# A change to a kernel

A Trainium2 kernel in raw Bass. Each change is traced through the code before it is run; then its result is given, and at the end why.

## The inputs

From the reference program:

~~~python
kernel_name = 'mk_conv_attn_hybrid_d2_conv_nhwc128_8b78d5'
~~~

The reference program's inputs, by name, type and shape:

~~~text
x: float32 [4, 32, 128, 128]
L0_conv_key_w: float32 [1, 16, 16, 9, 2]
L0_conv_key_skip_w: float32 [1, 16]
L0_conv_key_skip_b: float32 [16]
L0_conv_query_w: float32 [1, 16, 16, 9, 2]
L0_conv_query_skip_w: float32 [1, 16]
L0_conv_query_skip_b: float32 [16]
L0_conv_value_w: float32 [1, 16, 16, 9, 2]
L0_conv_value_skip_w: float32 [1, 16]
L0_conv_value_skip_b: float32 [16]
L0_conv_proj_w: float32 [16, 1, 32, 17, 2]
L0_conv_proj_skip_w: float32 [16, 1]
L0_conv_proj_skip_b: float32 [1]
L0_conv_norm1_g: float32 [1]
L0_conv_norm1_b: float32 [1]
L0_conv_attn_norm_g: float32 [1]
L0_conv_attn_norm_b: float32 [1]
L0_conv_norm2_g: float32 [1]
L0_conv_norm2_b: float32 [1]
L0_conv_mixer_w1: float32 [1, 1, 32, 17, 2]
L0_conv_mixer_skip_w1: float32 [1, 1]
L0_conv_mixer_skip_b1: float32 [1]
L0_conv_mixer_norm_g1: float32 [1]
L0_conv_mixer_norm_b1: float32 [1]
L0_conv_mixer_w2: float32 [1, 1, 32, 17, 2]
L0_conv_mixer_skip_w2: float32 [1, 1]
L0_conv_mixer_skip_b2: float32 [1]
L0_conv_mixer_norm_g2: float32 [1]
L0_conv_mixer_norm_b2: float32 [1]
L0_conv_mixer_out_g: float32 [1]
L0_conv_mixer_out_b: float32 [1]
L1_attn_rotation_params: float32 [16384]
L1_attn_entangle_params: float32 [16384]
L1_attn_Wq: float32 [128, 128]
L1_attn_Wk: float32 [128, 128]
L1_attn_Wv: float32 [128, 128]
L1_ffn_router_w: float32 [128, 8]
L1_ffn_router_b: float32 [8]
L1_ffn_expert_w: float32 [8, 128, 128]
L1_ffn_expert_b: float32 [8, 128]
~~~

## The kernel

This version passes the check below. Parts that the changes do not touch are left out, as marked.

~~~python
from contextlib import ExitStack
import numpy as np
import concourse.bass as bass
from concourse import mybir
F32 = mybir.dt.float32
F32R = mybir.dt.float32r
F16 = mybir.dt.float16
ALU = mybir.AluOpType
ACT = mybir.ActivationFunctionType
AX = mybir.AxisListType
P = 128
NB, NT, NH, NW = 4, 32, 128, 128
NI = NB * NT
HEADS = 16
# ... lines 15 to 23 left out
GRP = 4
# ... lines 25 to 33 left out
D = 128
# ... lines 35 to 38 left out
EXPERTS = 8
SCALARS = ['L0_conv_norm1_g', 'L0_conv_norm1_b', 'L0_conv_attn_norm_g', 'L0_conv_attn_norm_b',
# ... lines 41 to 44 left out
def tables():
# ... lines 46 to 55 left out
    low = np.zeros((ROWS, K17))
# ... lines 57 to 59 left out
    low[0, 0] = 1
# ... lines 61 to 73 left out
    house = np.eye(P) - 2.0 / (axis @ axis) * np.outer(axis, axis)
    house[:, P - 1] = 0.0
    pick = np.zeros((P, 2))
# ... lines 77 to 95 left out
class Chain:
    def __init__(self, eng, sem):
        self.eng, self.sem, self.n, self.off = eng, sem, 0, 0
    def step(self, ins):
        ins.then_inc(self.sem, 1)
        self.n += 1
        self.eng.wait_ge(self.sem, self.off + self.n)
    def enter(self, it, per):
        self.before, self.per = self.n, per
        self.off = it * per
    def leave(self, count):
        assert self.n - self.before == self.per, (self.n - self.before, self.per)
        self.n = self.before + self.per * count
        self.off = 0
# ... lines 110 to 112 left out
def over(ap, axis, n):
    shape = list(ap.shape)
    return ap.unsqueeze(axis).to_broadcast(shape[:axis] + [n] + shape[axis:])
def semaphores(nc, held, stage, names):
    made = {n: nc.alloc_semaphore(f"{stage}_{n}") for n in names.split()}
    held.extend(made.values())
    return Names(made)
def memory(nc, ctx, where):
    m = Views()
    def sb(scope, name, shape, dtype=F32):
# ... lines 123 to 126 left out
    m.ident = keep[:, 0:P]
    m.tie = keep[:, slice(*where['tie'])].rearrange("p (i j) -> p i j", i=EXPERTS)
    m.house = keep[:, slice(*where['house'])]
    m.pick = keep[:, slice(*where['pick'])]
# ... lines 131 to 135 left out
    m.gram = small[:, 176:208]
    m.pair = [ctx.enter_context(nc.psum_tensor(f"banks_{i}", [P, 1024], F32))[:, :] for i in range(4)]
    m.ps = [m.pair[i // 2][:, i % 2 * 512:i % 2 * 512 + 512] for i in range(8)]
    shared = sb(ctx, "row_stats_and_image_stage", [P, 2 * GRP * NW])
    m.st = shared[:, 0:6 * NI].rearrange("p (t s) -> p t s", s=6)
    with ExitStack() as l0:
# ... lines 142 to 149 left out
        m.rows, m.cols, m.batch, m.low, m.var = tab('rows', FM), tab('cols', FM), tab('batch'), tab('low'), tab('var')
# ... lines 151 to 169 left out
        m.turned = r[:, :]
# ... lines 171 to 181 left out
        norms = sb(l0, "norms", [P, 160])
        m.norms = [norms[:, 32 * i:32 * i + 32] for i in range(5)]
# ... lines 184 to 225 left out
    m.fk = sb(late, "token_factors", [P, 4, NI])
# ... lines 227 to 233 left out
        m.vH = sb(l1, "tokens_high", [P, 2, KT, D], F16)
        m.vL = sb(l1, "tokens_low", [P, 2, KT, D], F16)
        m.kH = sb(l1, "keys_high", [P, 2, SEQ], F16)
        m.kL = sb(l1, "keys_low", [P, 2, SEQ], F16)
# ... lines 238 to 246 left out
        m.centred = sb(l1, "centred", [P, 2, 4, D])
        m.mapH = sb(l1, "maps_high", [P, 2 * D], F16)
        m.mapL = sb(l1, "maps_low", [P, 2 * D], F16)
        m.gH = sb(l1, "form_high", [P, D], F16)
        m.gL = sb(l1, "form_low", [P, D], F16)
        m.wvH = sb(l1, "value_map_high", [P, D + 2], F16)
        m.wvL = sb(l1, "value_map_low", [P, D + 2], F16)
        m.identH = sb(l1, "identity_half", [P, P], F16)
        m.rowH = sb(l1, "norm_rows_high", [QW // P, 4, P], F16)
        m.rowL = sb(l1, "norm_rows_low", [QW // P, 4, P], F16)
        m.kb = sb(l1, "key_bias", [P, 2, KT])
        m.sumqk = sb(l1, "sums_of_squares", [P, 4, 2, QW // P])
        m.squares = sb(l1, "squares", [P, 2, 4 * D])
        m.rden = sb(l1, "reciprocals", [P, 8])
        m.fs = sb(l1, "scales", [P, 4])
        weights = sb(l1, "maps_and_expert_weights", [P, 18 * D])
        m.raw = weights[:, 0:5 * D].rearrange("p (k d) -> p k d", k=5)
        m.rawT = weights[:, 5 * D:10 * D].rearrange("p (k d) -> p k d", k=5)
        m.both = weights[:, 10 * D:13 * D]
        m.housed = weights[:, 13 * D:16 * D]
        m.housedT = weights[:, 16 * D:18 * D]
        m.w8 = weights[:, 0:EXPERTS * D + EXPERTS]
        m.bias = weights[:, EXPERTS * D + EXPERTS:2 * (EXPERTS * D + EXPERTS)]
        m.ones = sb(l1, "ones", [P, P])
        m.dump = sb(l1, "dump", [P, D])
        m.size = sb(l1, "sizes", [P, 12])
        m.root = sb(l1, "roots", [P, 8])
# ... lines 274 to 288 left out
def stage_tokens(nc, held, m, ins, const):
# ... lines 290 to 295 left out
    cols = ins['x'].rearrange("b t h w -> h (b t) w")
# ... lines 297 to 302 left out
    inside, mean, var, rstd, _ = m.norms
# ... lines 304 to 309 left out
    with nc.Block() as block:
        @block.sync
        def _(sp):
            for g in range(NG):
                if g >= SLOTS:
                    sp.wait_ge(s.first, g - SLOTS + 1)
                sp.dma_start(m.slots[:, g % SLOTS], cols[:, g * GRP:g * GRP + GRP, :]).then_inc(slot[g % SLOTS], 16)
                if g % 3 == 2 and g < 24:
                    r = slice(g // 3 * R, g // 3 * R + R)
                    sp.dma_start(m.a[:, r, :], x[:, r, :]).then_inc(arrived[g // 6], 16)
# ... lines 320 to 338 left out
        def _(act):
            def scalar(i):
                src = ins[SCALARS[i]]
                if len(src.shape) == 2:
                    src = src.rearrange("a b -> (a b)")
# ... lines 344 to 526 left out
    c.step(vec.scalar_tensor_tensor(out=im[:, 0:K17], in0=sc, scalar=-1.0, in1=cs, op0=ALU.mult, op1=ALU.subtract))
def effective_weights(vec, c, m, work):
# ... lines 529 to 542 left out
    for cpt, half in ((0, wre), (1, wim)):
        vec.tensor_copy(m.fewW[:, cpt, 0:36].rearrange("p (j i) -> p j i", j=4), over(half[:, 0:9, 0], 1, 4))
        vec.tensor_copy(m.fewW[:, cpt, 36:FEW], half[:, 0, 0:1].to_broadcast([64, 3]))
        pick = m.lowW[:, cpt].rearrange("p (a r k) -> p a r k", a=2, r=8)
        vec.tensor_copy(pick[:, 0], half[:, 0:8, 1:9])
        vec.tensor_copy(pick[:, 1], half[:, 18:26, 1:9])
def stage_modes(nc, held, m):
# ... lines 550 to 554 left out
    with nc.Block() as block:
        @block.vector
        def _(vec):
# ... lines 558 to 586 left out
            for part in (0, 1):
                v = m.modes[:, part].rearrange("p (r k) -> p r k", r=ROWS)
                pick = m.lowX[:, part].rearrange("p (a r k) -> p a r k", a=2, r=8)
# ... lines 590 to 649 left out
        def _(pool):
            f = m.ft.rearrange("p (a x) (b y) -> p a x b y", a=2, b=2)
            for x in (0, 1):
                pool.tensor_copy(m.feat0[:, K17 * x:K17 * x + K17, :].rearrange("p x (b y) -> p x b y", b=2),
                                 f[:, x, 0:K17, :, 0:K17])
# ... lines 655 to 674 left out
        def _(act):
            for r, cs in enumerate(hbanks):
                act.wait_ge(s.turned, r + 1)
                act.copy(m.gramT[:, cs[0]:cs[-1] + 1, :].rearrange("p c t -> p (c t)"),
                         m.ps[r % NBK][:, 0:P * len(cs)]).then_inc(s.copied, 1)
            n = len(hbanks)
            for u, rows in enumerate((P, FEW)):
                act.wait_ge(s.turned, n + u + 1)
                act.copy(m.modesT[0:rows, u].rearrange("p c t -> p (c t)"), m.ps[(n + u) % NBK][0:rows, 0:2 * P])\
                    .then_inc(s.copied, 1)
# ... lines 685 to 692 left out
def stage_scores(nc, held, m):
# ... lines 694 to 697 left out
    with nc.Block() as block:
# ... lines 699 to 702 left out
        def _(vec):
# ... lines 704 to 711 left out
            gram = over(m.gram, 1, HEADS)
# ... lines 713 to 740 left out
        def _(pool):
            pool.wait_ge(s.done, 1)
            pool.memset(m.probT, 0.0).then_inc(s.cleared, 1)
            pool.memset(m.mixT, 0.0).then_inc(s.cleared, 1)
        @block.scalar
        def _(act):
            for h in range(SPLIT):
                ins = act.activation(m.prod[:, 2, h, :], m.modesT[:, 0, 1, :], ACT.Copy, scale=m.aA[:, 0, h:h + 1])
            ins.then_inc(ready[2], 1)
            for h in range(HEADS):
                ins = act.activation(m.prod[:, 3, h, :], m.modesT[:, 0, 0, :], ACT.Copy, scale=m.aA[:, 2, h:h + 1])
            ins.then_inc(ready[3], 1)
            act.activation(m.col[:, 14:15], m.col[:, 0:1], ACT.Exp)
            act.wait_ge(s.sub, 1)
            act.activation(m.expo, m.score, ACT.Exp).then_inc(s.exp, 1)
        @block.tensor
        def _(pe):
            for j in (0, 1, 4, 2, 3):
                pe.wait_ge(ready[j], 2 if j == 2 else 1)
                for b in range(NB):
                    q = slice(NT * b, NT * b + NT)
                    if j == 4:
                        pe.matmul(m.ps[0][q, :], m.modesT[0:FEW, 1, 1, q], m.few[0:FEW, :, q], start=False, stop=False)
                    else:
                        mm = pe.matmul(m.ps[0][q, :], m.modesT[:, 0, j // 2, q], m.prod[:, j, :, q], start=(j == 0), stop=(j == 3))
            mm.then_inc(s.done, 1)
            pe.wait_ge(s.mixc, 1)
            pe.matmul(m.ps[6][:, 0:P], m.spreadc, m.mixT, start=True, stop=False)
            pe.matmul(m.ps[6][:, 0:P], m.unity[0:1, :], m.row8, start=False, stop=True).then_inc(s.mixed, 1)
def stage_mix(nc, held, m, mix):
# ... lines 771 to 776 left out
    with nc.Block() as block:
# ... lines 778 to 811 left out
        def _(act):
# ... lines 813 to 829 left out
            for k, (m0, n) in enumerate(MT):
                act.wait_ge(s.turned, k + 1)
                src = m.ps[k % 3][:, 0:2 * P].rearrange("p (c n) -> p c n", c=2)[:, :, 0:n]
                act.copy(m.modes[:, :, m0:m0 + n], src).then_inc(s.copied, 1)
        @block.sync
        def _(sp):
            for q in range(4):
                sp.wait_ge(s.added, NCH)
                sp.dma_start(mix[:, 32 * q:32 * q + 32, :], m.a[:, 32 * q:32 * q + 32, :]).then_inc(s.stored, 16)
            sp.wait_ge(s.stored, 64)
        @block.vector
        def _(vec):
# ... lines 842 to 849 left out
            for i, (k, q) in enumerate(steps):
# ... lines 851 to 853 left out
                for j, part, u in ((1, 1, w.ui), (0, 0, w.ur), (2, 0, w.ui)):
                    src = m.ps[2 * (i % 3) + part][0:n, :].rearrange("p (h t) -> p h t", h=4)
                    ins = vec.tensor_tensor(m.zprod[i % 4][0:n, j], src, over(u[0:n, k, 4 * q:4 * q + 4], 2, P), ALU.mult)
# ... lines 857 to 866 left out
        def _(pool):
            for i, (k, q) in enumerate(steps):
                n = MT[k][1]
                pool.wait_ge(s.used, i + 1)
                pool.wait_ge(s.scaled, i + 1)
                if q == 0:
                    reached(pool, s.reduced, k - 1)
                re, im = (m.zsum[k % 2][0:n, part, :, 4 * q:4 * q + 4].rearrange("p t h -> p h t") for part in (0, 1))
                z = m.zprod[i % 4]
                pool.tensor_tensor(re, z[0:n, 0], z[0:n, 1], ALU.subtract)
                pool.tensor_tensor(im, z[0:n, 2], z[0:n, 3], ALU.add).then_inc(s.summed, 1)
# ... lines 878 to 884 left out
    return vec.scalar_tensor_tensor(out=g[:, 0, :, 1], in0=ip, scalar=-1.0, in1=im_, op0=ALU.mult, op1=ALU.subtract)
# ... lines 886 to 903 left out
def stage_inverse(nc, held, m, kind, mix=None, ins=None):
# ... lines 905 to 917 left out
    def turned(r):
        n = len(COEF_BANKS[r])
        return m.ps[2 + r % 6][0:FM, 0:n * P].rearrange("p (t x) -> p t x", x=n)
# ... lines 921 to 963 left out
    with nc.Block() as block:
# ... lines 965 to 986 left out
        def _(pool):
            if kind == 'proj':
                first_mixer(pool)
            if kind == 'mix1':
                for b in range(len(sets)):
                    q = sets[b][0]
                    pool.wait_ge(arrived[q % 4], 16 * (q // 4 + 1))
                    pool.wait_ge(s.affine, b + 1)
                    pool.tensor_tensor(images(m.b, b), images(m.b, b), images(m.a, b), ALU.add).then_inc(s.added, 1)
                    pool.wait_ge(s.added, b + 1)
                    pool.wait_ge(s.ready, b + 1)
                    pool.tensor_copy(images(m.a, b), m.ust[:, b % 2, 0:width(b)]).then_inc(s.saved, 1)
            if kind == 'mix2':
                for b in range(len(sets)):
                    pool.wait_ge(s.lin, b + 1)
                    pool.tensor_tensor(images(m.b, b), images(m.b, b), images(m.a, b), ALU.add).then_inc(s.partly, 1)
# ... lines 1003 to 1060 left out
        def _(act):
# ... lines 1062 to 1075 left out
            def affine(b):
                q, j, gs = sets[b]
                store, k = (m.b, 0) if kind == 'mix1' else (m.a, 6)
                for i in range(len(gs)):
                    img = 12 * q + j + 3 * i
# ... lines 1081 to 1116 left out
        def _(vec):
# ... lines 1118 to 1128 left out
            def linear(b):
# ... lines 1130 to 1132 left out
                for i in range(len(gs)):
                    img = 12 * q + j + 3 * i
# ... lines 1135 to 1137 left out
            def statistics(b):
                vec.wait_ge(s.used, b + 1)
                q, j, gs = sets[b]
                for i in range(len(gs)):
                    img = 12 * q + j + 3 * i
                    vec.bn_stats((m.st if kind == 'mix2' else m.stat)[:, img, :], m.b[:, img, :])
            def gelu_statistics(b):
                vec.wait_ge(s.ready, b + 1)
                q, j, gs = sets[b]
                for i in range(len(gs)):
                    img = 12 * q + j + 3 * i
# ... lines 1149 to 1205 left out
def stage_factors(nc, held, m):
    s = semaphores(nc, held, "factors", "v ones sums summed added rooted row column scale")
    half = m.spare[:, 128:2176]
    ones, total, mean, var = m.spare[:, 0:P], half[:, 0:128], half[:, 128:256], half[:, 256:384]
    root, root2, t = half[:, 384:512], half[:, 512:640], half[:, 640:768]
# ... lines 1211 to 1215 left out
    var0, a2c, size, root0, fac = (m.col[:, 16 + j:17 + j] for j in range(5))
# ... lines 1217 to 1220 left out
        def _(pe):
            pe.wait_ge(s.ones, 1)
            for i, src in enumerate([total, t]):
                pe.wait_ge(s.sums, i + 1)
                pe.matmul(m.ps[i][:, 0:P], ones, src, start=True, stop=True).then_inc(s.summed, 1)
            pe.wait_ge(s.row, 1)
            pe.matmul(m.ps[2][:, 0:1], a2[0:1, :], ones[0:1, 0:1], start=True, stop=True).then_inc(s.column, 1)
        @block.scalar
        def _(act):
            act.wait_ge(s.added, 1)
            act.activation(root, root, ACT.Sqrt).then_inc(s.rooted, 1)
            act.wait_ge(s.added, 2)
            act.activation(root2, t, ACT.Sqrt).then_inc(s.rooted, 1)
            act.wait_ge(s.scale, 1)
            act.activation(root0, size, ACT.Sqrt).then_inc(s.rooted, 1)
# ... lines 1236 to 1287 left out
def stage_mixer(nc, held, m):
# ... lines 1289 to 1292 left out
    ones = m.unity
# ... lines 1294 to 1296 left out
    mean_g, var_g, var2, root2, cov, edge, gain, vm, root, lam = (m.col[:, 10 + j:11 + j] for j in range(10))
# ... lines 1298 to 1302 left out
    with nc.Block() as block:
        @block.tensor
        def _(pe):
            for r, (lo, hi) in enumerate(rounds):
                for xf in range(lo, hi):
                    at = m.ps[r][:, (xf - lo) * 2 * FM:(xf - lo) * 2 * FM + 2 * FM]
                    pe.matmul(at, m.half17H[:, :, xf], m.dft17P, start=True, stop=False)
                    mm = pe.matmul(at[:, 0:FM], m.half17L[:, :, xf], m.dft17P[:, 0], start=False, stop=True)
                mm.then_inc(s.second, 1)
                if r == 0:
                    pe.wait_ge(s.sums, 1)
                    pe.matmul(m.ps[5][:, 0:P], ones, total, start=True, stop=True)
                    pe.matmul(m.ps[6][:, 0:1], total, ones[:, 0:1], start=True, stop=True).then_inc(s.summed, 1)
            pe.wait_ge(s.sums, 2)
            pe.matmul(m.ps[6][:, 1:2], t, ones[:, 0:1], start=True, stop=True).then_inc(s.summed, 1)
            pe.wait_ge(s.spread, 1)
            pe.matmul(m.ps[7][:, 0:2 * P], ones, diag.rearrange("p c t -> p (c t)"), start=True, stop=True).then_inc(s.rows, 1)
        @block.scalar
        def _(act):
            act.activation(m.col[:, 31:32], m.unity[:, 0:1], ACT.Sqrt)
            for r, (lo, hi) in enumerate(rounds):
                act.wait_ge(s.second, r + 1)
                act.activation(m.feat[:, lo:hi, :], pieces(r, lo, hi)[:, :, 0], ACT.Copy, scale=2.0 ** -10).then_inc(s.evicted, 1)
            act.wait_ge(s.added, 1)
            act.activation(root2, root2, ACT.Sqrt).then_inc(s.rooted, 1)
            act.wait_ge(s.added, 2)
            act.activation(root, root, ACT.Sqrt).then_inc(s.rooted, 1)
        @block.vector
        def _(vec):
# ... lines 1332 to 1379 left out
            vec.tensor_scalar(root, vm, 0.0, EPS, ALU.max, ALU.add).then_inc(s.added, 1)
            vec.wait_ge(s.rooted, 2)
# ... lines 1382 to 1390 left out
            vec.tensor_scalar(diag[:, 1], m.ident, con, None, ALU.mult).then_inc(s.spread, 1)
# ... lines 1392 to 1396 left out
def row_factors(vec, c, st, fac, factor, rooted):
    mean, dev, t, q = (fac[:, i, :] for i in range(4))
    vec.tensor_tensor(t, st[:, :, 1], st[:, :, 4], ALU.add)
    c.step(vec.tensor_tensor(dev, st[:, :, 1], st[:, :, 4], ALU.subtract))
    vec.tensor_scalar(mean, t, 0.5, None, ALU.mult)
    c.step(vec.tensor_scalar(dev, dev, 0.5, None, ALU.mult))
    c.step(vec.tensor_tensor(dev, dev, dev, ALU.mult))
    c.step(vec.tensor_tensor(q, st[:, :, 2], st[:, :, 5], ALU.add))
    c.step(vec.scalar_tensor_tensor(out=dev, in0=q, scalar=1.0 / D, in1=dev, op0=ALU.mult, op1=ALU.add))
    vec.tensor_scalar(dev, dev, EPS, None, ALU.add).then_inc(factor, 1)
    vec.wait_ge(rooted, 1)
    c.step(vec.reciprocal(dev, dev))
def row_variance(vec, c, m, part, factor):
    mean, dev, t, q = (m.fac[:, i, part] for i in range(4))
    st = m.st[:, part, :]
# ... lines 1412 to 1418 left out
    c.step(vec.tensor_tensor(q, st[:, :, 2], st[:, :, 5], ALU.add))
    yield
    c.step(vec.scalar_tensor_tensor(out=dev, in0=q, scalar=1.0 / D, in1=dev, op0=ALU.mult, op1=ALU.add))
    vec.tensor_scalar(dev, dev, EPS, None, ALU.add).then_inc(factor, 1)
    yield
    c.step(vec.tensor_tensor(t, m.b[:, part, D - 1], mean, ALU.subtract))
    c.step(vec.scalar_tensor_tensor(out=mean, in0=t, scalar=-TILT, in1=mean, op0=ALU.mult, op1=ALU.add))
    yield
def row_shift(vec, c, m, part, factor):
# ... lines 1428 to 1526 stand in the diff
STEPS = CHUNKS * KT
LEAD = 3
DEEP = 3
PERQ = QW // P
TILT = 1.0 / (float(D) ** 0.5 - 1.0)
# ... lines 1532 to 1545 left out
def side_uses():
    order = [('turn', 0, 0), ('turn', 0, 1)] + [('norm', 0, i) for i in range(4)]
    order += [('query', 0, 0), ('norms', 0), ('query', 0, 1), ('turn', 1, 0), ('turn', 1, 1)]
    placed = [(norm_at(n, i), ('norm', n, i)) for n in range(1, CHUNKS) for i in range(4)]
    placed += [(turn_at(n, low), ('turn', n, low)) for n in range(2, CHUNKS) for low in (0, 1)]
    placed += [(norms_at(n), ('norms', n)) for n in range(1, CHUNKS)]
    placed += [(query_at(c, h), ('query', c, h)) for c in range(1, CHUNKS) for h in (0, 1)]
    placed += [(result_at(c, j), ('result', c, j)) for c in range(CHUNKS) for j in range(3)]
    placed += [(WEIGHTS_AT[i], ('weights', i)) for i in range(5)]
    order += [key for _, key in sorted(placed, key=lambda p: p[0])]
# ... lines 1556 to 1564 stand in the diff
    def side(key):
        i, n = use[key]
        return m.ps[6 + i], full[i], free[i], n
    def begin(pe, key):
        bank, _, freed, n = side(key)
# ... lines 1570 to 1572 left out
    def arrive(eng, key):
        bank, filled, _, n = side(key)
        eng.wait_ge(filled, n + 1)
        return bank
    def key_part(n):
        return slice(n % QN * QW, n % QN * QW + QW)
    with nc.Block() as block:
        @block.tensor
        def _(pe):
            def scores(t):
# ... lines 1583 to 1585 left out
                if k == 0:
                    pe.wait_ge(s.query_low, 2 * c + 2)
# ... lines 1588 to 1597 left out
            def values(t):
# ... lines 1599 to 1604 left out
                for i, (value, weight) in enumerate(((m.vH, m.wH), (m.vL, m.wH), (m.vH, m.wL))):
                    if i == 2:
                        pe.wait_ge(s.low, t + 1)
                    for h in (0, 1):
                        mm = pe.matmul(m.ps[4 + h], value[:, par, k, :], weight[:, t % DEEP, 512 * h:512 * h + 512],
# ... lines 1610 to 1618 stand in the diff
                    mm = pe.transpose(bank[:, j * P:j * P + P], src[:, n // QN % 2, n % QN * PERQ + j, :], m.identH[:, :])
                mm.then_inc(full[use['turn', n, low][0]], 1)
            def norm(n, i):
                if i == 0:
                    pe.wait_ge(s.turned, 4 * n + 4)
                bank = begin(pe, ('norm', n, i))
                par = n // QN % 2
# ... lines 1626 to 1630 left out
                mm.then_inc(full[use['norm', n, i][0]], 1)
            def norms(n):
                pe.wait_ge(s.reduced, 4 * (n + 1))
                bank = begin(pe, ('norms', n))
                pe.transpose(bank[0:PERQ, 0:P], m.sumqk[:, n % 4, 0, :], m.ident).then_inc(full[use['norms', n][0]], 1)
            def query(c, h):
# ... lines 1637 to 1642 left out
                mm.then_inc(full[use['query', c, h][0]], 1)
            def result(c, j):
# ... lines 1645 to 1650 left out
                mm.then_inc(full[use['result', c, j][0]], 1)
            def weights(i):
                bank = begin(pe, ('weights', i))
                if i == 0:
                    pe.wait_ge(f.loaded, 32)
# ... lines 1656 to 1659 left out
                elif i == 3:
                    pe.wait_ge(f.squared, 1)
# ... lines 1662 to 1665 left out
                mm.then_inc(full[use['weights', i][0]], 1)
            def turn_next(t):
                pe.wait_ge(f.normed, t + 1)
                reached(pe, f.low, t - 1)
                for j in range(GRP):
                    mm = pe.transpose(m.ps[t % 2][:, j * P:j * P + P], m.ln[:, t % 4, j, :], m.ident)
                mm.then_inc(f.turned, 1)
            def logit_next(t):
                pe.wait_ge(f.low, t + 1)
                for j in range(GRP):
                    at = (t * GRP + j) * 2 * EXPERTS
                    part, cols = m.ps[2][:, at:at + 2 * EXPERTS], slice(EC, EC + 2 * EXPERTS)
                    pe.matmul(part, m.lnH[:, t, j, :], m.w8H[:, cols], start=True, stop=False)
# ... lines 1679 to 1686 stand in the diff
            norms(0)
            query(0, 1)
            turn(1, 0)
            turn(1, 1)
            for t in range(LEAD):
# ... lines 1692 to 1731 left out
        def _(act):
            def square(n, i):
                bank = arrive(act, ('norm', n, i))
                if 4 * n + i >= 2:
                    act.wait_ge(s.reduced, 4 * n + i - 1)
                act.activation(m.squares[:, i % 2, :], bank, ACT.Square).then_inc(s.squared, 1)
                act.wait_ge(s.squared, 4 * n + i + 1)
                act.sem_inc(free[use['norm', n, i][0]], 1)
# ... lines 1740 to 1744 left out
            def normed_next(t):
                for j in range(GRP):
                    img = t * GRP + j
                    e = act.activation(m.ln[:, t % 4, j, 0:D - 1], m.b[:, img, 0:D - 1], ACT.Identity,
                                       scale=m.fac[:, 1, img:img + 1], bias=m.fac[:, 2, img:img + 1])
                e.then_inc(f.normed, 1)
# ... lines 1751 to 1757 stand in the diff
                c, k = divmod(t, KT)
                act.wait_ge(s.scored, t + 1)
                if c % QN == 0 and k % PERQ == 0:
                    act.wait_ge(s.key_bias, c + k // PERQ + 1)
                act.activation(m.inner[:, t % 2, :], m.pair[t % 2], ACT.Exp, scale=m.fs[:, 1:2],
                               bias=m.kb[:, c // QN % 2, k:k + 1]).then_inc(s.inner, 1)
# ... lines 1764 to 1776 left out
            act.wait_ge(f.factor, 1)
            act.activation(m.fac[:, 1, 0:NI - PERQ], m.fac[:, 1, 0:NI - PERQ], ACT.Sqrt).then_inc(f.rooted, 1)
            leave(CHUNKS - 1)
            act.wait_ge(f.factor, 2)
            act.wait_ge(f.ones, 1)
# ... lines 1782 to 1787 left out
            act.wait_ge(f.factor, 4)
            act.activation(m.fac[:, 1, LAST], m.fac[:, 1, LAST], ACT.Sqrt).then_inc(f.rooted, 1)
# ... lines 1790 to 1793 left out
        def _(vec):
            def turned(n, low, i):
                if n >= 2 * QN and low == 0 and i == 0:
                    vec.wait_ge(s.scored, KT * QN * (n // QN - 1))
                bank = arrive(vec, ('turn', n, low)).bitcast(F16)
                at = n % QN * QW + 512 * i
                vec.tensor_copy((m.kL if low else m.kH)[:, n // QN % 2, at:at + 512], bank[:, 512 * i:512 * i + 512])\
                    .then_inc(s.turned, 1)
                if i == 1:
                    vec.wait_ge(s.turned, 4 * n + 2 * low + 2)
                    vec.sem_inc(free[use['turn', n, low][0]], 1)
            def reduce(n, i):
                vec.wait_ge(s.squared, 4 * n + i + 1)
                vec.tensor_reduce(m.sumqk[:, n % 4, :, 2 * i:2 * i + 2].rearrange("p x t -> p t x"),
                                  m.squares[:, i % 2, :].rearrange("p (t x d) -> p t x d", t=2, x=2), AX.X, ALU.add)\
                    .then_inc(s.reduced, 1)
            def norms(n):
# ... lines 1811 to 1820 left out
                vec.sem_inc(free[use['norms', n][0]], 1)
            def query_high(c, h):
# ... lines 1823 to 1825 left out
            def query_low(c, h):
# ... lines 1827 to 1839 left out
            def inverse(c, j):
# ... lines 1841 to 1845 left out
            def result(c, n):
                j, i = n // 3, n % 3
                bank = side(('result', c, j))[0]
                img = c * PERQ + n
                vec.wait_ge(s.inverse, 6 * c + 2 * j + 2)
                vec.scalar_tensor_tensor(out=m.b[:, img, :], in0=bank[:, 130 * i:130 * i + D], scalar=m.rden[:, i:i + 1],
                                         in1=m.b[:, img, :], op0=ALU.mult, op1=ALU.add).then_inc(s.done, 1)
                if n == tiles(j)[-1]:
                    vec.wait_ge(s.done, img + 1)
                    vec.sem_inc(free[use['result', c, j][0]], 1)
            def statistics(c, n):
                img = c * PERQ + n
                vec.wait_ge(s.done, img + 1)
                return vec.bn_stats(m.st[:, img, :], m.b[:, img, :])
            def weights(i):
# ... lines 1861 to 1870 left out
                vec.sem_inc(free[use['weights', i][0]], 1)
            def largest(i):
# ... lines 1873 to 1878 left out
                else:
# ... lines 1880 to 1882 left out
                    vec.tensor_tensor(m.wsize[:, 0:1], m.wsize[:, 0:1], m.wsize[:, 1:2], ALU.max).then_inc(f.squared, 1)
            def split_weights(i):
# ... lines 1885 to 1891 left out
                else:
                    part = slice(512 * (i - 1), 512 * i)
                    e = vec.scalar_tensor_tensor(out=m.w8L[:, part], in0=m.w8[:, part], scalar=up, in1=m.w8H[:, part],
                                                 op0=ALU.mult, op1=ALU.subtract)
                    if i == 2:
                        e.then_inc(f.weights, 1)
# ... lines 1898 to 1913 stand in the diff
            for h in (0, 1):
                query_high(0, h)
                query_low(0, h)
            for low in (0, 1):
# ... lines 1918 to 1975 left out
            vec.wait_ge(f.rooted, 1)
# ... lines 1977 to 1996 left out
            vec.wait_ge(f.rooted, 2)
# ... lines 1998 to 2001 left out
        def _(pool):
            done = 0
            def after(e):
# ... lines 2005 to 2007 left out
                pool.wait_ge(s.pool_v, done)
            def prepare(n, i):
                if n >= 2 * QN and i == 0:
                    pool.wait_ge(s.valued, KT * QN * (n // QN - 1))
                par, g = n // QN % 2, i // 4
                img, tile = n * PERQ + 4 * g, n % QN * PERQ + 4 * g
                cols = slice(0, D - 1)
                x, t = m.b[:, img:img + 4, cols], m.centred[:, g, :, cols]
                high, low = m.vH[:, par, tile:tile + 4, cols], m.vL[:, par, tile:tile + 4, cols]
                if i % 4 == 0:
                    after(pool.tensor_tensor(t, x, over(m.fk[:, 0, img:img + 4], 2, D - 1), ALU.subtract))
                elif i % 4 == 1:
                    after(pool.tensor_tensor(t, t, over(m.fk[:, 1, img:img + 4], 2, D - 1), ALU.mult))
                elif i % 4 == 2:
# ... lines 2022 to 2028 stand in the diff
                    _, filled, _, u = side(('result', c - 1, 2))
                    pool.wait_ge(filled, u + 1)
                if i % 2 == 0:
                    pool.wait_ge((s.left_a, s.left_b)[h], c + 1)
# ... lines 2033 to 2042 stand in the diff
            for c in range(1, CHUNKS):
                for k in range(KT):
                    if c == CHUNKS - 1 and k == 4:
                        pool.wait_ge(s.low, c * KT + k + 1)
                        pool.memset(m.ln[:, :, :, D - 1:D], 1.0).then_inc(f.ones, 1)
                    if k < 4:
                        pool.wait_ge(s.low, c * KT + k + 1)
                        split(c - 1, k)
                    if c + QN < CHUNKS and 4 <= k < 12:
                        pool.wait_ge(s.low, c * KT + k + 1)
                        prepare(c + QN, k - 4)
            for i in range(4):
# ... lines 2055 to 2060 stand in the diff
                    sp.wait_ge(s.scored, KT * (c - 1))
                for src, dst in ((m.rowH, m.qH), (m.rowL, m.qL)):
                    sp.dma_start(dst[D - 1:D, c % 2, :].rearrange("p (i t) -> p i t", i=PERQ), src[:, c % 4, :])\
                        .then_inc(row[c % 2], 16)
                if c == 2:
                    with nc.allow_non_contiguous_dma(reason="weights of the experts, once"):
                        sp.dma_start(m.w8[:, 0:EC].rearrange("p (e c) -> p e c", e=EXPERTS),
                                     ins['L1_ffn_expert_w'].rearrange("e d c -> d e c")).then_inc(f.loaded, 16)
                        sp.dma_start(m.w8[:, EC:], ins['L1_ffn_router_w']).then_inc(f.loaded, 16)
                        sp.wait_ge(f.cleared, 1)
                        sp.dma_start(m.bias[D - 1:D, 0:EC].rearrange("p (e c) -> p e c", e=EXPERTS),
                                     ins['L1_ffn_expert_b'].unsqueeze(0)).then_inc(f.biased, 16)
                        sp.dma_start(m.bias[D - 1:D, EC:], ins['L1_ffn_router_b'].unsqueeze(0)).then_inc(f.biased, 16)
# ... lines 2074 to 2089 left out
def gate_algebra(vec, c, m, s, k, first):
# ... lines 2091 to 2097 left out
    vec.scalar_tensor_tensor(out=logit, in0=wide[:, :, 1], scalar=down, in1=logit, op0=ALU.mult, op1=ALU.add)\
# ... lines 2099 to 2101 left out
    vec.tensor_tensor(ex, logit, over(top, 2, EXPERTS), ALU.subtract).then_inc(s.shifted, 1)
# ... lines 2103 to 2110 left out
    c.step(vec.scalar_tensor_tensor(out=gate, in0=cnt, scalar=1.5, in1=ex, op0=ALU.is_lt, op1=ALU.mult))
# ... lines 2112 to 2120 left out
def stage_ffn(nc, held, m, out, s):
# ... lines 2122 to 2131 left out
    with nc.Block() as block:
        @block.sync
        def _(sp):
            for g in range(NG):
                sp.wait_ge(s.result, (g + 1) * GRP)
                sp.dma_start(out_img[:, g * GRP:g * GRP + GRP, :], m.y[:, g % 2]).then_inc(stored[g % 2], 16)
            for u in (0, 1):
                sp.wait_ge(stored[u], NG // 2 * 16)
        @block.tensor
        def _(pe):
            def turn(t):
# ... lines 2143 to 2147 left out
            def logit(t):
# ... lines 2149 to 2152 left out
                for j in range(GRP):
                    at = ((t - first[k]) * GRP + j) * 2 * EXPERTS
                    part, cols = m.ps[6][:, at:at + 2 * EXPERTS], slice(EXPERTS * D, EXPERTS * D + 2 * EXPERTS)
# ... lines 2156 to 2159 left out
            def expert(n):
                t, j = divmod(n, GRP)
                pe.wait_ge(s.low, t + 1)
                for h, bank in ((0, m.ps[DBANK[n % 3]]), (1, m.ps[ABANK[n % 2]])):
# ... lines 2164 to 2167 left out
                    cols = slice(512 * h, 512 * h + 512)
# ... lines 2169 to 2179 left out
        def _(act):
            def normed(t, tiles):
                reached(act, s.turned, t - 3)
                for j in tiles:
                    img = t * GRP + j
# ... lines 2185 to 2217 left out
        def _(vec):
# ... lines 2219 to 2222 left out
            def add(n, e):
# ... lines 2224 to 2234 left out
                vec.scalar_tensor_tensor(out=m.u[:, n % 4, :], in0=m.ps[DBANK[n % 3]][:, e * D:e * D + D],
                                         scalar=m.gate[:, n, e:e + 1], in1=acc, op0=ALU.mult, op1=ALU.add)\
                    .then_inc(s.chain, 1)
# ... lines 2238 to 2255 left out
        def _(pool):
            for n in range(NI + 2):
# ... lines 2258 to 2268 left out
                if 0 <= n - 2 < NI:
# ... lines 2270 to 2272 left out
                    pool.wait_ge(s.chain, place[v, 3] + 1)
# ... lines 2274 to 2276 left out
def build(nc, ins, const, where, out, upto=99):
    with ExitStack() as ctx:
        mix = nc.dram_tensor("mixed_scratch", (NI, NH, NW), F32, kind="Internal").ap()
        m = memory(nc, ctx, where)
        held, ffn = [], []
        stages = [
            lambda: stage_tokens(nc, held, m, ins, const),
            lambda: stage_modes(nc, held, m),
            lambda: stage_scores(nc, held, m),
            lambda: stage_mix(nc, held, m, mix),
            lambda: stage_inverse(nc, held, m, 'proj', mix=mix, ins=ins),
            lambda: stage_factors(nc, held, m),
# ... lines 2289 to 2295 stand in the diff
        for i, stage in enumerate(stages[:upto]):
            if i == 6:
                nc.clear_and_free_semaphores(held)
                held.clear()
                nc.all_engine_barrier()
                ffn.append(ffn_semaphores(nc, held))
# ... lines 2302 to 2308 left out
def kernel(**inputs):
# ... lines 2310 to 2312 left out
    arrays, ins = {}, {}
    for name in NAMES:
        a = np.ascontiguousarray(inputs[name])
        arrays[f"in_{name}"] = a
        ins[name] = nc.dram_tensor(f"in_{name}", a.shape, mybir.dt.from_np(a.dtype), kind="ExternalInput").ap()
# ... lines 2318 to 2324 left out
~~~

## The check

Each version is built for the chip and then run in the instruction-level simulator with its race detector on. The run must end, and the outputs must be finite and agree with the reference within bounds. A version can fail by a data race, a semaphore race, a deadlock, NaN or inf, wrong values, a read of memory that it has not written, or a refusal by the build. The simulator fills memory that was never written with NaN and refuses most reads of bytes that still belong to an earlier tile.

## Change 1, to the kernel above

~~~diff
--- before.py
+++ after.py
@@ -1428,99 +1428,96 @@
     c.step(vec.reciprocal(m.fac[:, 1, part], m.fac[:, 1, part]))
     vec.scalar_tensor_tensor(out=m.fac[:, 2, part], in0=m.fac[:, 0, part], scalar=-1.0, in1=m.fac[:, 1, part],
                              op0=ALU.mult, op1=ALU.mult).then_inc(factor, 1)
-def stage_maps(nc, held, m, ins):
-    s = semaphores(nc, held, "maps", "v loaded turned turned_copied maps maps_copied housed housed_copied gram squares "
+def maps_programs(nc, held, m, ins):
+    s = semaphores(nc, held, "maps", "v formed loaded turned turned_copied maps maps_copied housed housed_copied gram squares "
                    "totals sized rooted scaled split factor rooted_rows cast")
     names = ['L1_attn_rotation_params', 'L1_attn_entangle_params', 'L1_attn_Wq', 'L1_attn_Wk', 'L1_attn_Wv']
     raw, rawT, both, housed, housedT = m.raw, m.rawT, m.both, m.housed, m.housedT
     size, root, fs = m.size, m.root, m.fs
-    with nc.Block() as block:
-        @block.sync
-        def _(sp):
-            for i, n in enumerate(names):
-                src = ins[n]
-                if len(src.shape) == 1:
-                    src = src.rearrange("(d e) -> d e", d=D)
-                sp.dma_start(raw[:, i, :], src).then_inc(s.loaded, 16)
-        @block.tensor
-        def _(pe):
-            pe.wait_ge(s.loaded, 80)
-            for i in range(5):
-                mm = pe.transpose(m.ps[i // 4][:, (i % 4) * D:(i % 4) * D + D], raw[:, i, :], m.ident)
-            mm.then_inc(s.turned, 1)
-            pe.wait_ge(s.turned_copied, 2)
-            for i in (0, 1):
-                mm = pe.matmul(m.ps[2][:, i * D:i * D + D], rawT[:, i, :], rawT[:, 2 + i, :], start=True, stop=True)
-            mm.then_inc(s.maps, 1)
-            pe.wait_ge(s.maps_copied, 1)
-            pe.matmul(m.ps[3][:, 0:3 * D], m.house, both[:, :], start=True, stop=True).then_inc(s.housed, 1)
-            for i in (0, 1):
-                mm = pe.matmul(m.ps[4][:, i * D:i * D + D], both[:, i * D:i * D + D], m.house, start=True, stop=True)
-            mm.then_inc(s.housed, 1)
-            pe.wait_ge(s.housed_copied, 2)
-            pe.matmul(m.ps[5][:, 0:D], housedT[:, 0:D], housedT[:, D:2 * D], start=True, stop=True).then_inc(s.gram, 1)
-            pe.wait_ge(s.squares, 1)
-            pe.matmul(m.ps[6][:, 0:3], m.ones[:, :], size[:, 0:3], start=True, stop=True).then_inc(s.totals, 1)
-        @block.scalar
-        def _(act):
-            act.wait_ge(s.factor, 1)
-            act.activation(m.fk[:, 1], m.fk[:, 1], ACT.Sqrt).then_inc(s.rooted_rows, 1)
-            act.wait_ge(s.turned, 1)
-            act.copy(rawT[:, 4, :], m.ps[1][:, 0:D]).then_inc(s.turned_copied, 1)
-            act.wait_ge(s.housed, 2)
-            act.copy(housedT[:, :], m.ps[4][:, 0:2 * D]).then_inc(s.housed_copied, 1)
-            act.wait_ge(s.sized, 1)
-            act.activation(root[:, 0:2], size[:, 4:6], ACT.Sqrt).then_inc(s.rooted, 1)
-        @block.vector
-        def _(vec):
-            c = Chain(vec, s.v)
-            vec.memset(m.ones[:, :], 1.0)
-            vec.memset(m.vH[:, :, :, D - 1:D], 1.0)
-            vec.memset(m.vL[:, :, :, D - 1:D], 0.0)
-            vec.tensor_copy(m.identH[:, :], m.ident)
-            row_factors(vec, c, m.st, m.fk, s.factor, s.rooted_rows)
-            last = m.b[:, :, D - 1]
-            c.step(vec.tensor_tensor(m.fk[:, 2], last, m.fk[:, 0], ALU.subtract))
-            c.step(vec.scalar_tensor_tensor(out=m.fk[:, 0], in0=m.fk[:, 2], scalar=-TILT, in1=m.fk[:, 0],
-                                            op0=ALU.mult, op1=ALU.add))
-            vec.wait_ge(s.turned, 1)
-            vec.tensor_copy(rawT[:, 0:4, :].rearrange("p k d -> p (k d)"), m.ps[0][:, :]).then_inc(s.turned_copied, 1)
-            vec.wait_ge(s.turned_copied, 2)
-            vec.tensor_copy(both[:, 2 * D:3 * D], rawT[:, 4, :])
-            vec.wait_ge(s.maps, 1)
-            vec.tensor_copy(both[:, 0:2 * D], m.ps[2][:, 0:2 * D])
-            vec.drain().then_inc(s.maps_copied, 1)
-            vec.wait_ge(s.housed, 1)
-            vec.tensor_copy(housed[:, :], m.ps[3][:, 0:3 * D]).then_inc(s.housed_copied, 1)
-            vec.wait_ge(s.housed_copied, 2)
-            for i in range(3):
-                part = housed[:, i * D:i * D + D]
-                c.step(vec.tensor_tensor_reduce(m.dump[:, :], part, part, 1.0, 0.0, ALU.mult, ALU.add, size[:, i:i + 1]))
-            vec.drain().then_inc(s.squares, 1)
-            vec.wait_ge(s.totals, 1)
-            c.step(vec.tensor_copy(size[:, 6:9], m.ps[6][:, 0:3]))
-            c.step(vec.tensor_tensor(size[:, 4:5], size[:, 6:7], size[:, 7:8], ALU.max))
-            c.step(vec.tensor_scalar(size[:, 4:5], size[:, 4:5], 1e-30, None, ALU.max))
-            vec.tensor_scalar(size[:, 5:6], size[:, 8:9], 1e-30, None, ALU.max).then_inc(s.sized, 1)
-            vec.wait_ge(s.sized, 1)
-            vec.wait_ge(s.rooted, 1)
-            c.step(vec.reciprocal(root[:, 2:4], root[:, 0:2]))
-            c.step(vec.reciprocal(root[:, 4:5], size[:, 4:5]))
-            vec.tensor_scalar(fs[:, 0:1], size[:, 4:5], -2.0 ** -30, None, ALU.mult)
-            vec.tensor_scalar(fs[:, 1:2], size[:, 4:5], 2.0 ** -8, None, ALU.mult)
-            c.step(vec.tensor_scalar(root[:, 2:5], root[:, 2:5], 2.0 ** 15, None, ALU.mult))
-            vec.wait_ge(s.gram, 1)
-            vec.tensor_scalar(m.mapH[:, :], housed[:, 0:2 * D], root[:, 2:3], None, ALU.mult)
-            vec.tensor_scalar(m.wvH[:, 0:D], housed[:, 2 * D:3 * D], root[:, 3:4], None, ALU.mult)
-            vec.tensor_copy(m.wvH[:, D:D + 2], m.pick)
-            vec.memset(m.wvL[:, D:D + 2], 0.0)
-            c.step(vec.tensor_scalar(m.gH[:, :], m.ps[5][:, 0:D], root[:, 4:5], None, ALU.mult))
-            vec.scalar_tensor_tensor(out=m.mapL[:, :], in0=housed[:, 0:2 * D], scalar=root[:, 2:3], in1=m.mapH[:, :],
-                                     op0=ALU.mult, op1=ALU.subtract)
-            vec.scalar_tensor_tensor(out=m.wvL[:, 0:D], in0=housed[:, 2 * D:3 * D], scalar=root[:, 3:4],
-                                     in1=m.wvH[:, 0:D], op0=ALU.mult, op1=ALU.subtract)
-            vec.scalar_tensor_tensor(out=m.gL[:, :], in0=m.ps[5][:, 0:D], scalar=root[:, 4:5], in1=m.gH[:, :],
-                                     op0=ALU.mult, op1=ALU.subtract)
+    def on_sync(sp):
+        for i, n in enumerate(names):
+            src = ins[n]
+            if len(src.shape) == 1:
+                src = src.rearrange("(d e) -> d e", d=D)
+            sp.dma_start(raw[:, i, :], src).then_inc(s.loaded, 16)
+    def on_tensor(pe):
+        pe.wait_ge(s.loaded, 80)
+        for i in range(5):
+            mm = pe.transpose(m.ps[i // 4][:, (i % 4) * D:(i % 4) * D + D], raw[:, i, :], m.ident)
+        mm.then_inc(s.turned, 1)
+        pe.wait_ge(s.turned_copied, 2)
+        for i in (0, 1):
+            mm = pe.matmul(m.ps[2][:, i * D:i * D + D], rawT[:, i, :], rawT[:, 2 + i, :], start=True, stop=True)
+        mm.then_inc(s.maps, 1)
+        pe.wait_ge(s.maps_copied, 1)
+        pe.matmul(m.ps[3][:, 0:3 * D], m.house, both[:, :], start=True, stop=True).then_inc(s.housed, 1)
+        for i in (0, 1):
+            mm = pe.matmul(m.ps[4][:, i * D:i * D + D], both[:, i * D:i * D + D], m.house, start=True, stop=True)
+        mm.then_inc(s.housed, 1)
+        pe.wait_ge(s.housed_copied, 2)
+        pe.matmul(m.ps[5][:, 0:D], housedT[:, 0:D], housedT[:, D:2 * D], start=True, stop=True).then_inc(s.gram, 1)
+        pe.wait_ge(s.squares, 1)
+        pe.matmul(m.ps[4][:, 0:3], m.ones[:, :], size[:, 0:3], start=True, stop=True).then_inc(s.totals, 1)
+    def on_scalar(act):
+        act.wait_ge(s.factor, 1)
+        act.activation(m.fk[:, 1], m.fk[:, 1], ACT.Sqrt).then_inc(s.rooted_rows, 1)
+        act.wait_ge(s.turned, 1)
+        act.copy(rawT[:, 4, :], m.ps[1][:, 0:D]).then_inc(s.turned_copied, 1)
+        act.wait_ge(s.housed, 2)
+        act.copy(housedT[:, :], m.ps[4][:, 0:2 * D]).then_inc(s.housed_copied, 1)
+        act.wait_ge(s.sized, 1)
+        act.activation(root[:, 0:2], size[:, 4:6], ACT.Sqrt).then_inc(s.rooted, 1)
+    def on_vector(vec):
+        c = Chain(vec, s.v)
+        vec.memset(m.ones[:, :], 1.0)
+        vec.memset(m.vH[:, :, :, D - 1:D], 1.0)
+        vec.memset(m.vL[:, :, :, D - 1:D], 0.0)
+        vec.tensor_copy(m.identH[:, :], m.ident)
+        row_factors(vec, c, m.st, m.fk, s.factor, s.rooted_rows)
+        last = m.b[:, :, D - 1]
+        c.step(vec.tensor_tensor(m.fk[:, 2], last, m.fk[:, 0], ALU.subtract))
+        c.step(vec.scalar_tensor_tensor(out=m.fk[:, 0], in0=m.fk[:, 2], scalar=-TILT, in1=m.fk[:, 0],
+                                        op0=ALU.mult, op1=ALU.add))
+        vec.sem_inc(s.formed, 1)
+        vec.wait_ge(s.turned, 1)
+        vec.tensor_copy(rawT[:, 0:4, :].rearrange("p k d -> p (k d)"), m.ps[0][:, :]).then_inc(s.turned_copied, 1)
+        vec.wait_ge(s.turned_copied, 2)
+        vec.tensor_copy(both[:, 2 * D:3 * D], rawT[:, 4, :])
+        vec.wait_ge(s.maps, 1)
+        vec.tensor_copy(both[:, 0:2 * D], m.ps[2][:, 0:2 * D])
+        vec.drain().then_inc(s.maps_copied, 1)
+        vec.wait_ge(s.housed, 1)
+        vec.tensor_copy(housed[:, :], m.ps[3][:, 0:3 * D]).then_inc(s.housed_copied, 1)
+        vec.wait_ge(s.housed_copied, 2)
+        for i in range(3):
+            part = housed[:, i * D:i * D + D]
+            c.step(vec.tensor_tensor_reduce(m.dump[:, :], part, part, 1.0, 0.0, ALU.mult, ALU.add, size[:, i:i + 1]))
+        vec.drain().then_inc(s.squares, 1)
+        vec.wait_ge(s.totals, 1)
+        c.step(vec.tensor_copy(size[:, 6:9], m.ps[4][:, 0:3]))
+        c.step(vec.tensor_tensor(size[:, 4:5], size[:, 6:7], size[:, 7:8], ALU.max))
+        c.step(vec.tensor_scalar(size[:, 4:5], size[:, 4:5], 1e-30, None, ALU.max))
+        vec.tensor_scalar(size[:, 5:6], size[:, 8:9], 1e-30, None, ALU.max).then_inc(s.sized, 1)
+        vec.wait_ge(s.sized, 1)
+        vec.wait_ge(s.rooted, 1)
+        c.step(vec.reciprocal(root[:, 2:4], root[:, 0:2]))
+        c.step(vec.reciprocal(root[:, 4:5], size[:, 4:5]))
+        vec.tensor_scalar(fs[:, 0:1], size[:, 4:5], -2.0 ** -30, None, ALU.mult)
+        vec.tensor_scalar(fs[:, 1:2], size[:, 4:5], 2.0 ** -8, None, ALU.mult)
+        c.step(vec.tensor_scalar(root[:, 2:5], root[:, 2:5], 2.0 ** 15, None, ALU.mult))
+        vec.wait_ge(s.gram, 1)
+        vec.tensor_scalar(m.mapH[:, :], housed[:, 0:2 * D], root[:, 2:3], None, ALU.mult)
+        vec.tensor_scalar(m.wvH[:, 0:D], housed[:, 2 * D:3 * D], root[:, 3:4], None, ALU.mult)
+        vec.tensor_copy(m.wvH[:, D:D + 2], m.pick)
+        vec.memset(m.wvL[:, D:D + 2], 0.0)
+        c.step(vec.tensor_scalar(m.gH[:, :], m.ps[5][:, 0:D], root[:, 4:5], None, ALU.mult))
+        vec.scalar_tensor_tensor(out=m.mapL[:, :], in0=housed[:, 0:2 * D], scalar=root[:, 2:3], in1=m.mapH[:, :],
+                                 op0=ALU.mult, op1=ALU.subtract)
+        vec.scalar_tensor_tensor(out=m.wvL[:, 0:D], in0=housed[:, 2 * D:3 * D], scalar=root[:, 3:4],
+                                 in1=m.wvH[:, 0:D], op0=ALU.mult, op1=ALU.subtract)
+        vec.scalar_tensor_tensor(out=m.gL[:, :], in0=m.ps[5][:, 0:D], scalar=root[:, 4:5], in1=m.gH[:, :],
+                                 op0=ALU.mult, op1=ALU.subtract).then_inc(s.cast, 1)
+    return s, on_sync, on_tensor, on_scalar, on_vector
 QW = 1024
 QN = SEQ // QW
 CHUNKS = NB * QN
@@ -1556,9 +1553,10 @@
     return {key: (i % 2, i // 2) for i, key in enumerate(order)}
 def stage_attention(nc, held, m, ins, f):
     s = semaphores(nc, held, "attn", "scored inner outer high low valued left_a left_b split prepared pool_v turned "
-                   "prepared_v vec_v squared reduced key_bias norms query_high query_low row0 row1 inverse done full0 full1 "
+                   "vec_v squared reduced key_bias norms query_high query_low row0 row1 inverse done full0 full1 "
                    "free0 free1")
     full, free, row = [s.full0, s.full1], [s.free0, s.free1], [s.row0, s.row1]
+    maps, maps_sync, maps_tensor, maps_scalar, maps_vector = maps_programs(nc, held, m, ins)
     use = side_uses()
     up, down = m.wsize[:, 4:5], m.wsize[:, 5:6]
     EC = EXPERTS * D
@@ -1610,9 +1608,7 @@
                                        start=(k == 0 and i == 0), stop=(k == KT - 1 and i == 2))
                 mm.then_inc(s.valued, 1)
             def turn(n, low):
-                pe.wait_ge(s.prepared, 2 * n + 1)
-                if n == 0:
-                    pe.wait_ge(s.prepared_v, 1)
+                pe.wait_ge(s.prepared, 2 * n + 2)
                 bank = begin(pe, ('turn', n, low)).bitcast(F16)
                 src = m.vL if low else m.vH
                 for j in range(PERQ):
@@ -1679,8 +1675,10 @@
                     mm = pe.matmul(part[:, 0:EXPERTS], m.lnL[:, t, j, :], m.w8H[:, cols][:, 0:EXPERTS],
                                    start=False, stop=True)
                 mm.then_inc(f.logits, 1)
+            maps_tensor(pe)
             turn(0, 0)
             turn(0, 1)
+            pe.wait_ge(maps.cast, 1)
             for i in range(4):
                 norm(0, i)
             query(0, 0)
@@ -1751,7 +1749,15 @@
             def high_next(t):
                 act.wait_ge(f.turned, t + 1)
                 act.copy(m.lnH[:, t], banked(m, t % 2)).then_inc(f.high, 1)
+            maps_scalar(act)
             act.activation(m.rden[:, 7:8], m.ident[:, 0:1], ACT.Exp)
+            for low in (0, 1):
+                bank = arrive(act, ('turn', 0, low)).bitcast(F16)
+                for i in (0, 1):
+                    act.copy((m.kL if low else m.kH)[:, 0, 512 * i:512 * i + 512], bank[:, 512 * i:512 * i + 512])\
+                        .then_inc(s.turned, 1)
+                act.wait_ge(s.turned, 2 * low + 2)
+                act.sem_inc(free[use['turn', 0, low][0]], 1)
             for i in range(4):
                 square(0, i)
             for t in range(STEPS):
@@ -1898,16 +1904,8 @@
             def low_next(t):
                 vec.wait_ge(f.high, t + 1)
                 vec.tensor_tensor(m.lnL[:, t], banked(m, t % 2), m.lnH[:, t], ALU.subtract).then_inc(f.low, 1)
-            c = chain = Chain(vec, s.vec_v)
-            cols, img = slice(0, D - 1), slice(4, 8)
-            x, u = m.b[:, img, cols], m.centred[:, 1, :, cols]
-            c.step(vec.tensor_tensor(u, x, over(m.fk[:, 0, img], 2, D - 1), ALU.subtract))
-            c.step(vec.tensor_tensor(u, u, over(m.fk[:, 1, img], 2, D - 1), ALU.mult))
-            c.step(vec.tensor_copy(m.vH[:, 0, img, cols], u))
-            vec.tensor_tensor(m.vL[:, 0, img, cols], u, m.vH[:, 0, img, cols], ALU.subtract).then_inc(s.prepared_v, 1)
-            for low in (0, 1):
-                turned(0, low, 0)
-                turned(0, low, 1)
+            maps_vector(vec)
+            chain = Chain(vec, s.vec_v)
             for i in range(4):
                 reduce(0, i)
             norms(0)
@@ -2022,7 +2020,7 @@
                     after(pool.tensor_copy(high, t))
                 else:
                     pool.tensor_tensor(low, t, high, ALU.subtract).then_inc(s.prepared, 1)
-                    pool.wait_ge(s.prepared, 2 * n + g if n else 1)
+                    pool.wait_ge(s.prepared, 2 * n + g + 1)
             def split(c, i):
                 h, part = i // 2, slice(i // 2 * 512, i // 2 * 512 + 512)
                 if i == 0 and c:
@@ -2033,10 +2031,8 @@
                     after(pool.tensor_copy(m.oH[:, part], m.oS[:, part]))
                 else:
                     pool.tensor_tensor(m.oL[:, part], m.oS[:, part], m.oH[:, part], ALU.subtract).then_inc(s.split, 1)
-            for i in range(4):
-                prepare(0, i)
-            pool.wait_ge(s.prepared_v, 1)
-            for n in range(1, QN + 1):
+            pool.wait_ge(maps.formed, 1)
+            for n in range(QN + 1):
                 for i in range(8):
                     prepare(n, i)
             pool.memset(m.bias, 0.0).then_inc(f.cleared, 1)
@@ -2055,6 +2051,7 @@
                 split(CHUNKS - 1, i)
         @block.sync
         def _(sp):
+            maps_sync(sp)
             for c in range(CHUNKS):
                 sp.wait_ge(s.norms, 2 * c + 2)
                 if c >= 2:
@@ -2289,7 +2286,6 @@
             lambda: stage_inverse(nc, held, m, 'mix1', ins=ins),
             lambda: stage_mixer(nc, held, m),
             lambda: stage_inverse(nc, held, m, 'mix2'),
-            lambda: stage_maps(nc, held, m, ins),
             lambda: stage_attention(nc, held, m, ins, ffn[0]),
             lambda: stage_ffn(nc, held, m, out, ffn[0]),
         ]
~~~

### Trace

1. The diff, in order.
- `stage_maps` becomes `maps_programs`. Its own Block is gone, and four engine functions plus `s` are returned. Semaphore `formed` is added, and `cast` gets an increment on the `gL` write. The totals matmul moves from `m.ps[6]` to `m.ps[4]`.
- Attention semaphores: `prepared_v` is dropped and `maps_programs` is called.
- PE `turn` waits `s.prepared >= 2 * n + 2` in place of `2 * n + 1` plus `prepared_v`.
- PE start: `maps_tensor(pe)`, the two turns, then `pe.wait_ge(maps.cast, 1)` before `norm(0, i)`.
- Scalar start: `maps_scalar(act)`, then act copies turns (0,0) and (0,1) into `kH` and `kL`, with increments of `s.turned` and `free`.
- Vector start: `maps_vector(vec)`. The centring of images 4 to 7 and `turned(0, ...)` are gone.
- Pool: the `prepare` wait becomes `2 * n + g + 1`. The loop is `range(QN + 1)` with 8 steps each, behind `maps.formed`.
- Sync: `maps_sync(sp)` comes first. The stage list loses `stage_maps`.

2. Totals in `ps[4]`. PE writes `ps[4][:, 0:2*D]` for the second `housed`, and act copies it and increments `housed_copied`. Vector waits `housed_copied >= 2` before the three reductions, and its drain increments `squares`. PE waits `squares` and then writes `ps[4][:, 0:3]` with `start=True`. The earlier reader is finished by then. Vector reads `ps[4][:, 0:3]` only after `totals`. Banks 6 and 7 are now touched only through `side`, so the move keeps the maps off the turn banks.

3. Do the attention matmuls reuse banks 0 to 5 too early? Scores use `pair[0]` and `pair[1]` (banks 0 to 3), and values use banks 4 and 5. All come after `pe.wait_ge(maps.cast, 1)` in PE program order. `cast` rides on the last `ps[5]` reader, which is also the last instruction of the vector's maps program. The earlier copies from `ps[0]`, `ps[2]`, `ps[3]` and `ps[4]` stand before it in the vector's strict FIFO. Act's reads of `ps[1]` and `ps[4]` were waited for through `turned_copied` and `housed_copied`. The banks close.

4. Semaphore `prepared`. For n=0, pool increments at i=3 (value 1, waits 2*0+0+1=1) and at i=7 (value 2, waits 2). For n=1 the values are 3 and 4, and for n=4 they are 9 and 10. `turn(0, ·)` waits 2, `turn(1, ·)` waits 4 and `turn(15, ·)` waits 32 = 16*2. Only pool increments it. The counts agree.

5. Inputs of `prepare`. The last writes of `fk[:, 0]` and `fk[:, 1]` are made by vector through `c.step`, which waits for each. `vec.sem_inc(s.formed, 1)` follows the last wait, and pool waits on `formed`. The `vH` and `vL` column memsets and `identH` precede those chain steps on vector. PE reaches them through `formed`, pool and `prepared`. All were written before they are read.

6. Semaphore `turned` now has two incrementers: act for values 1 to 4, vector for n>=1. Could vector's 5th come before act's 4th? Vector's `turned(1, ...)` starts from `arrive` on `full` of turn (1,0). PE issues that turn after `norm(0, 0)`, which does `pe.wait_ge(s.turned, 4 * n + 4)` = 4. Value 5 therefore follows value 4. Act's waits of 2 and 4 see only act's own increments. No semaphore race here.

7. `free`. Turn (0,0) is use (bank 0, n=0), turn (0,1) is (bank 1, 0), norm (0,0) is (0,1) and norm (0,1) is (1,1). Act now frees the first two, and it frees the norms too. The later frees by vector each follow a later fill on the same bank. `begin`'s wait is in left-out lines, but its protocol is unchanged.

8. Deadlock. Sync issues the five loads, and PE waits 80 = 5*16. Act waits `factor`, which vector produces in `row_factors`. PE waits `turned_copied` 2 (one from act, one from vector). Vector then waits `maps`, `housed`, `totals`, `rooted` and `gram`, each produced earlier in the other engines' programs. Pool needs only `formed`, and PE's turn(0,0) needs pool. Vector's maps program does not wait on a turn. No cycle.

9. `fs`. Act's Exp uses `m.fs[:, 1:2]` after `scored`, hence after PE's `cast` wait and after vector's write. Closed.

10. Aliases inside `weights`, [P, 18*128 = 2304] floats:
- `raw` is columns 0 to 640 and `rawT` is 640 to 1280.
- `both` is 1280 to 1664 and `housed` is 1664 to 2048.
- `housedT` is 2048 to 2304.
- `w8` is 0 to 1032, since EXPERTS*D+EXPERTS = 1032.
- `bias` is 1032 to 2064.

So `bias` lies over the end of `rawT`, all of `both`, all of `housed` and 16 columns of `housedT`. What kept them apart was the end of the maps Block, which is now gone.

11. Who writes `w8`? Sync does, at c == 2, after `sp.wait_ge(s.norms, 2 * c + 2)` = 6. Those norms come after vector's maps program in vector's order, so this write is behind the maps reads of `raw` and `rawT`.

12. Who writes `bias` first? Pool: `pool.memset(m.bias, 0.0).then_inc(f.cleared, 1)`, directly after the `range(QN + 1)` loop. Which waits precede it on pool?
- `pool.wait_ge(maps.formed, 1)`.
- `pool_v` waits in `after`, on pool's own work.
- `s.prepared` waits, also pool's own.
- `if n >= 2 * QN and i == 0` is `n >= 8`, and n is at most 4, so the `valued` wait is never issued.

Pool therefore depends on vector only as far as `formed`.

13. What does vector do after `formed`? It writes `rawT[:, 0:4, :]` (columns 640 to 1152, overlapping `bias` at 1032 to 1152), `both` and `housed`. It reads `housed` in the three reductions, in `mapH`, `wvH` and `mapL`, and last in `wvL`. Act writes `rawT[:, 4]` (1152 to 1280) and `housedT`. PE reads `rawT`, `both` and `housedT`. Nothing in the pool program waits for `cast`, `gram` or any other of these, and nothing in the maps waits for `cleared`. The memset and these accesses are unordered in both directions.

14. Could timing hide it? Pool first runs 5*8 = 40 operations of about 508 elements, so the memset may well land after the maps, and the values may come out right. That is not an order. The Trainium skill's overview states that engines run in parallel and synchronise only through semaphores. A detector that asks for an ordering edge finds none.

15. Other reuse: the centring in `m.centred[:, 1]` is now pool's alone, and `rden[:, 7:8]` and `dump` do not collide in the printed lines. Lines 2302 to 2308, which may hold index-dependent code in `build`, are left out.

16. Weighing: banks, semaphore counts and waits close. The fault that holds on every schedule is pool's memset of `m.bias` over `rawT`, `both`, `housed` and `housedT`, ordered only by `formed`, which precedes all of their uses. The forecast is a data race in SBUF. Wrong values would need the memset to overtake the maps in time, which is less likely and would be reported as the race anyway.

Verdict before the run: it fails with a data race (chance of passing: 6 in 100).

### Result

The version failed with a data race.

~~~text
RaceCondition: Single-core race (core 0)
WRITE(maps_and_expert_weights) without proper synchronization with prior op READ(maps_and_expert_weights) which is DVE instruction #1206, but this WRITE is only synchronized with DVE instructions through #1204.
Prior Instruction I-17954 : DVE TensorCopy wait:S[maps_turned_copied]>=2 out=[dt.float32@maps_and_expert_weights_set+1536:[[2304, 128], [1, 128]]] in=[dt.float32@maps_and_expert_weights_set+1152:[[2304, 128], [1, 128]]] 
Current Instruction I-22281 :  PL Memset wait:S[attn_prepared]>=10 out=[dt.float32@maps_and_expert_weights_set+1032:[[2304, 128], [1, 1032]]] mode=Const constant=0  update:S[ffn_cleared]++1
~~~

## Trying a fix

Step 12 found this fault: the Memset at column 1032 is the write of `m.bias`, and DVE #1206 is the copy of `rawT[:, 4, :]` (1152) into `both` (1536). Pool's order reaches only #1204. It needs a wait for `maps.cast`, placed at the memset so that `prepare` stays overlapped.

~~~diff
--- before.py
+++ after.py
@@ -2036,4 +2036,5 @@
                 for i in range(8):
                     prepare(n, i)
+            pool.wait_ge(maps.cast, 1)
             pool.memset(m.bias, 0.0).then_inc(f.cleared, 1)
             for c in range(1, CHUNKS):
~~~

`cast` rides on the vector's last maps instruction, behind its waits on `turned_copied`, `housed_copied`, `totals` and `gram`, so it covers the vector, PE and act accesses under `bias`. It is incremented once, and no maps program waits for the pool, so neither a count nor a cycle is at risk. The remaining risk is a second race that the first report hid, perhaps through an alias in left-out lines; the printed orders otherwise close. Chance of passing: 85 in 100.

The patched version passed the check.

The pass confirms that a Pool wait for `maps.cast` suffices in the simulator; the patched version was not run on a chip. It cures the fault and keeps the merge: `prepare` still overlaps the maps, and only the memset of `m.bias` loses that overlap, since the printed Pool work behind it waits for `s.low` anyway. `m.w8` needs no such wait if, as the printed lines suggest, the vector's `norms` raises `s.norms`: sync's wait then puts its load behind the maps. The increments of `s.norms` and `s.low` stand in left-out lines.

## Why change 1 failed

The rule is the Trainium skill's overview: engines run in parallel and synchronise only through semaphores, and unsynchronised concurrent access to the same memory is a real hazard. A wait for an early milestone such as `formed` orders only what precedes its increment, so scratch that is used later needs a later wait. In the passing kernel the maps were a separate stage with their own Block, whose end likely separated the accesses.

A chip could be harmed, with zeros landing in the maps or map data in the bias. Pool's 40 earlier operations may hide it; not run.

The trace in hindsight. The forecast was right, by the right cause. Step 12 decided it, on the layout of step 10.

Step 16 is false where it says `formed` "precedes all of their uses". The scalar engine's `act.copy(rawT[:, 4, :], ...)` waits for `factor` and `turned`, not for `formed`, so it may run before `formed`. The vector uses do follow it, and the race stands.

Step 10's claim that the Block end kept the accesses apart is an inference about the builder. The `begin` wait in step 7 rested on left-out lines. The pass of the patched version supports, in the simulator only, that the bank and count checks closed.

To carry over. When a stage loses its own Block and is merged into the next, list every buffer that shares bytes with its scratch. For each engine's first write there, find an order that covers the scratch's last use of those bytes, not merely an earlier milestone such as `formed`.
